# A change to a kernel

A Trainium2 kernel in Tile for eight cores. Each change is traced through the code before it is run; then its result is given, and at the end why.

## The inputs

From the reference program:

~~~python
kernel_name = 'mk_adaln_d1_jaxref_r4_b65933'
~~~

The reference program's inputs, by name, type and shape, before any split over the cores:

~~~text
L0_attn_x: bfloat16 [1, 2048, 512]
L0_attn_Wq: bfloat16 [512, 512]
L0_attn_Wk: bfloat16 [128, 512]
L0_attn_Wv: bfloat16 [128, 512]
L0_attn_Wo: bfloat16 [512, 512]
L0_ffn_router_w: bfloat16 [512, 64]
L0_ffn_router_bias: bfloat16 [64]
L0_ffn_wg: bfloat16 [64, 512, 128]
L0_ffn_wu: bfloat16 [64, 512, 128]
L0_ffn_wd: bfloat16 [64, 128, 512]
L0_ffn_swg: bfloat16 [2, 512, 512]
L0_ffn_swu: bfloat16 [2, 512, 512]
L0_ffn_swd: bfloat16 [2, 512, 512]
L0_c: bfloat16 [1, 512]
L0_wmod: bfloat16 [512, 3072]
~~~

## The kernel

This version passes the check below. Parts that the changes do not touch are left out, as marked.

~~~python
import contextlib
import numpy as np
import ml_dtypes
import concourse.bass as bass
import concourse.tile as tile
from concourse import mybir
from concourse.libnrt import PhysicalAddress, get_dma_mask_from_physical, logical_to_physical_core_id
BF = mybir.dt.bfloat16
F32 = mybir.dt.float32
F16 = mybir.dt.float16
I32 = mybir.dt.int32
ACT = mybir.ActivationFunctionType
OP = mybir.AluOpType
# ... lines 14 to 16 left out
W = 16
X = 8
NX = 8 * X
XU = X
WX = 4
# ... lines 22 to 25 left out
def _tables():
# ... lines 27 to 60 left out
    percore = np.concatenate(
        [msink.reshape(8, 128, 256), ones.reshape(8, 128, 256), keep, pw.reshape(8, 128, NX)],
        axis=2,
    ).astype(bf)
    iw = np.broadcast_to((BIG + np.arange(W))[:, None], (W, 64)).reshape(-1)
    ix = (WX * np.arange(X)[None, None, :] + np.arange(WX)[:, None, None] + 1 + np.zeros((1, 8, 1))).reshape(-1)
    half = np.broadcast_to(np.concatenate([iw, ix])[None], (128, 1024 + NX * WX)).astype(np.float16)
    e = np.arange(64)
    blk = ((e[:, None] // 8 == e[None, :] // 8) & (e[:, None] < e[None, :])).astype(np.float32)
    xc = np.where(np.arange(8)[None, :, None] == (e // 8)[:, None, None], np.arange(X)[None, None, :], -100).reshape(64, NX)
    thr = np.broadcast_to(W + WX * np.arange((128 - W) // WX)[None], (64, (128 - W) // WX))
# ... lines 72 to 74 left out
def kernel(tc, ins, outs):
# ... lines 76 to 87 left out
    NT = (128 - W) // WX
    with (
        tc.sbuf_pool(name="cst", bufs=1) as cst,
        tc.sbuf_pool(name="wrk", bufs=1) as wrk,
        tc.sbuf_pool(name="rot", bufs=2) as rot,
        tc.psum_pool(name="ps", bufs=1) as ps,
        contextlib.ExitStack() as scopes,
    ):
        att_scope = tc.sbuf_pool(name="att", bufs=1)
        att = att_scope.__enter__()
        def psA(name, dt=F32):
            n = 1024 if dt == F32 else 2048
            return ps.tile([128, n], dt, tag="A", bufs=2, name=name)
        def psB(name, dt=F32):
            n = 512 if dt == F32 else 1024
            return ps.tile([128, n], dt, tag="B", bufs=4, name=name)
        nc.scalar.preload_act_table_set("natural_log_exp_and_others")
        wkr = att.tile([128, 2, 512], BF, name="wkr")
        wqr = att.tile([128, 4, 512], BF, tag="wqr", name="wqr")
        wm = [att.tile([128, 4, 512], BF, name="wm%d" % j) for j in range(6)]
# ... lines 108 to 131 left out
        cco = cst.tile([128, 514 + NX], BF, name="cco")
# ... lines 133 to 138 left out
        wor = att.tile([128, 4, 512], BF, name="wor")
# ... lines 140 to 148 left out
        chf = cst.tile([128, 1024 + NX * WX], F16, name="chf")
# ... lines 150 to 152 left out
        ce = cst.tile([64, 64 + NX + NT + 1], F32, name="ce")
        nc.sync.dma_start(out=ce[:], in_=d_e64[:, :])
        blk = ce[:, 0:64]
        xc = ce[:, 64 : 64 + NX]
        thr = ce[:, 64 + NX : 64 + NX + NT]
        elc = ce[:, 64 + NX + NT :]
# ... lines 159 to 179 left out
        mx = [att.tile([128, 128], BF, name="mx%d" % q) for q in range(2)]
# ... lines 181 to 185 left out
        def fill(ap, n):
            for _ in range(n):
                nc.tensor.matmul(ap, lhsT=zero[:, 0:128], rhs=zero[:, 0 : ap.shape[-1]], start=True, stop=True)
        fill(warm[:, 0:512], 13)
# ... lines 190 to 199 left out
        nc.vector.tensor_tensor(out=sc[:], in0=cf[:], in1=rc[:], op=OP.mult)
        shl = wrk.tile([128, 4, 2], BF, name="shl")
        nc.vector.tensor_copy(shl[:, :, 0], sc[:])
        nc.vector.tensor_tensor(out=shl[:, :, 1], in0=sc[:], in1=shl[:, :, 0], op=OP.subtract)
        def mod_mm(pm, n, j, strided):
            for ch in range(4):
                cols = slice(ch, 512, 4) if strided else slice(ch * 128, ch * 128 + 128)
                for k in range(4):
                    nc.tensor.matmul(
                        pm[:, 8 * n + 2 * ch : 8 * n + 2 * ch + 2],
# ... lines 210 to 222 left out
        xn = att.tile([128, 5, 512], BF, name="xn")
        def ln1_stats(t):
            st = rot.tile([128, 6], F32, name="st1", bufs=4)
# ... lines 226 to 228 left out
        def ln1_rstd(a, b):
            lnv = rot.tile([128, 5], F32, name="lnv")
# ... lines 231 to 234 left out
        def ln1_norm_act(t):
            nc.vector.tensor_scalar(
                out=nb1[:, t : t + 1], in0=mv1[:, t, 0:1], scalar1=rs1[:, t : t + 1], scalar2=-1.0, op0=OP.mult, op1=OP.mult
            )
            nc.scalar.activation(xn[:, t, :], xt[:, t, :], ACT.Identity, scale=rs1[:, t : t + 1], bias=nb1[:, t : t + 1])
        def ln1_norm(t, eng):
            n = 32 if t == 4 else 128
            eng.tensor_scalar(
                out=xn[0:n, t, :], in0=xt[0:n, t, :], scalar1=mv1[0:n, t, 0:1], scalar2=rs1[0:n, t : t + 1],
                op0=OP.subtract, op1=OP.mult,
            )
        wqT = att.tile([128, 4, 512], BF, name="wqT")
        hT = att.tile([128, 4, 544], BF, name="hT")
        wkT = att.tile([128, 4, 2, 128], BF, name="wkT")
        def wk_transpose():
# ... lines 250 to 253 left out
            nc.scalar.activation(
                wkT[:].rearrange("p c h n -> p h c n"),
                pt[:].rearrange("p (h n) -> p h n", h=2)[:, :, 0:512].rearrange("p h (c n) -> p h c n", c=4),
                ACT.Copy,
            )
        ph = [psB("pt_h", BF) for c in range(4)]
# ... lines 260 to 272 left out
        fill(warm[:, 0:512], 3)
        h_transpose(2)
        h_transpose(3)
        fill(warm[:, 0:512], 6)
# ... lines 277 to 292 left out
        def wqT_copy(c):
            wo_ = wqT[:, c, :].rearrange("p (g v d) -> p g v d", g=4, v=4)
            wi_ = pwq[:, c * 512 : (c + 1) * 512].rearrange("p (v g d) -> p g v d", g=4, v=4)
            if c < 2:
                nc.scalar.activation(wo_, wi_, ACT.Copy)
            else:
                nc.vector.tensor_copy(wo_, wi_)
        ca = wrk.tile([128, 4], F32, name="ca")
        nc.vector.tensor_scalar(out=ca[:], in0=m1[:, 4:8], scalar1=1.0, scalar2=None, op0=OP.add)
        for c in range(4):
            if c % 2 == 0:
                nc.vector.tensor_scalar(
                    out=hT[:, c, :], in0=ph[c][:, 0:544], scalar1=ca[:, c : c + 1], scalar2=m1[:, c : c + 1], op0=OP.mult, op1=OP.add
                )
            else:
                nc.scalar.activation(hT[:, c, :], ph[c][:, 0:544], ACT.Identity, scale=ca[:, c : c + 1], bias=m1[:, c : c + 1])
        for c in (0, 2, 1, 3):
# ... lines 310 to 316 stand in the diff
        k0 = wrk.tile([128, 1], F32, name="k0")
        nc.vector.tensor_tensor(out=k0[:], in0=pk[:, 512:513], in1=cco[:, 513:514], op=OP.mult)
        nc.scalar.activation(kT[:, 256:512], pk[:, 256:512], ACT.Copy)
        keep = wrk.tile([128, 1], F32, name="keep")
        nc.gpsimd.tensor_copy(keep[:], cco[:, 512:513])
        for n0, n1 in ((0, 256), (512, 544)):
            nc.vector.tensor_scalar(out=kT[:, n0:n1], in0=pk[:, n0:n1], scalar1=keep[:], scalar2=k0[:], op0=OP.mult, op1=OP.add)
        qT = att.tile([128, 4, 256], BF, name="qT")
        for g2 in range(2):
            pq = psB("pq")
            for gg in range(2):
                g = 2 * g2 + gg
                for c in range(4):
                    nc.tensor.matmul(
                        pq[:, gg * 256 : (gg + 1) * 256],
                        lhsT=wqT[:, c, g * 128 : (g + 1) * 128],
                        rhs=hT[:, c, 256:512],
                        start=(c == 0),
                        stop=(c == 3),
                    )
            qo = qT[:, 2 * g2 : 2 * g2 + 2, :].rearrange("p g q -> p (g q)")
            if g2 == 0:
# ... lines 339 to 352 stand in the diff
        x1 = wrk.tile([128, 2, 512], F32, name="x1")
        def max_unit(qt, u, fill=True):
            k2, g = u // 4, u % 4
            pA = psA("pS")
            base = qt * 128
            def s_mm(c0, c1, k0, start, stop):
                for kk in range(2):
                    r = slice(32 * (2 * k2 + kk), 32 * (2 * k2 + kk) + 32)
                    nc.tensor.matmul(
                        pA[:, kk * 512 + c0 : kk * 512 + c1],
                        lhsT=qT[r, g, base : base + 128],
                        rhs=kT[r, k0 : k0 + c1 - c0],
# ... lines 365 to 367 left out
            if fill:
# ... lines 369 to 385 left out
        def max_end(qt, k2):
            pt = psB("pt_m", BF)
            r = slice(64 * k2, 64 * k2 + 64)
            nc.tensor.transpose(pt[r, 0:128], mx[qt][:, r], ident)
            nc.vector.scalar_tensor_tensor(
                out=R[qt][r, :].rearrange("p (g q) -> p g q", g=4),
# ... lines 392 to 395 left out
                op1=OP.mult,
            )
        def exp_unit(qt, u, wide):
# ... lines 399 to 404 left out
            else:
                os = [psB("pSTa")[:], psB("pSTb")[:]]
# ... lines 407 to 409 left out
            for kk in range(2):
                r = slice(32 * (2 * k2 + kk), 32 * (2 * k2 + kk) + 32)
                nc.tensor.matmul(os[kk], lhsT=onesL[r, var, :], rhs=R[qt][r, :], start=False, stop=True)
# ... lines 413 to 417 left out
            if kb != 1:
                sg_ = 1 if kb == 0 else -1
                po = pT[qt][:, kb, 2 * k2 : 2 * k2 + 2, :].rearrange("p a (g q) -> p (a g) q", g=4)
                nc.gpsimd.affine_select(
                    out=po, in_=po, pattern=[[0, 8], [-sg_, 128]], compare_op=OP.is_ge, fill=0.0, base=-1 if kb == 0 else 0,
                    channel_multiplier=sg_,
                )
        def sink_unit(qt):
            pB = psB("pSs")
# ... lines 427 to 431 left out
            for kv in range(4):
                r = slice(32 * kv, 32 * kv + 32)
                nc.tensor.matmul(pB[r, :], lhsT=onesL[r, 0, 0:32], rhs=R[qt][r, :], start=False, stop=False)
# ... lines 435 to 441 left out
        def yz_alloc(qt):
            YZ[qt] = (psB("pY"), psB("pZ"))
        def yz_unit(qt, kb, first, last):
# ... lines 445 to 451 left out
            for kv in range(4):
                r = slice(32 * kv, 32 * kv + 32)
                if kb < 3:
                    nc.tensor.matmul(pY[r, :], lhsT=V[:, qt + kb, r], rhs=pT[qt][:, kb, kv, :], start=first, stop=last)
                else:
                    nc.tensor.matmul(pY[r, :], lhsT=V[r, 4, 0:32], rhs=pTs[qt][r, :], start=first, stop=last)
        def att_out(qt):
            pY, pZ = YZ[qt]
            lz = rot.tile([128, 512], F32, name="lz", bufs=1)
            nc.scalar.activation(lz[:], pZ[:], ACT.Ln)
            rec = rot.tile([128, 512], F32, name="rec", bufs=1)
            nc.scalar.activation(rec[:], lz[:], ACT.Exp, scale=-1.0)
            yT = rot.tile([128, 4, 128], BF, name="yT")
            nc.vector.tensor_tensor(out=yT[:].rearrange("p g q -> p (g q)"), in0=pY[:], in1=rec[:], op=OP.mult)
            return yT
        def wo_transpose(g):
            pt = psB("pt_wo", BF)
            for t in range(4):
                nc.tensor.transpose(pt[:, t * 128 : (t + 1) * 128], wop[:, t, g, :], ident)
            nc.scalar.activation(woT[:, g, :], pt[:, 0:512], ACT.Copy)
        def mod_part(pm, n, j, strided, chs):
            for ch in chs:
                cols = slice(ch, 512, 4) if strided else slice(ch * 128, ch * 128 + 128)
                for k in range(4):
                    nc.tensor.matmul(
                        pm[:, 8 * n + 2 * ch : 8 * n + 2 * ch + 2],
                        lhsT=wm[j][:, k, cols],
                        rhs=shl[:, k, :],
                        start=(k == 0),
                        stop=(k == 3),
                    )
        max_unit(0, 0)
# ... lines 484 to 489 stand in the diff
        nc.gpsimd.tensor_scalar(out=sgn[:], in0=m2[:], scalar1=0.0, scalar2=-0.5, op0=OP.is_ge, op1=OP.add)
        ab = wrk.tile([128, 4], F32, name="ab")
        nc.gpsimd.tensor_tensor(out=ab[:], in0=m2[:], in1=sgn[:], op=OP.mult)
        nc.gpsimd.tensor_scalar(out=ab[:], in0=ab[:], scalar1=0.125, scalar2=4.0, op0=OP.max, op1=OP.mult)
        gab = wrk.tile([128, 4], F32, name="gab")
        nc.gpsimd.tensor_tensor(out=gab[:], in0=ab[:], in1=sgn[:], op=OP.mult)
        pv4 = psB("pv4")
        for c in range(4):
            for kv in range(4):
                r = slice(32 * kv, 32 * kv + 32)
                nc.tensor.matmul(pv4[r, 0:32], lhsT=hT[:, c, 512:544], rhs=wkT[:, c, 1, r], start=(c == 0), stop=(c == 3))
        nc.scalar.activation(V[:, 4, 0:32], pv4[:, 0:32], ACT.Copy)
        woT = wrk.tile([128, 4, 512], BF, tag="woT", name="woT")
        wop = att.tile([128, 4, 4, 128], BF, tag="wqr", name="wop")
        for t in range(4):
            nc.scalar.activation(
                wop[:, t, :, :].rearrange("p g (v d) -> p g v d", v=4),
                wor[:, t, :].rearrange("p (v g d) -> p g v d", v=4, g=4),
                ACT.Copy,
# ... lines 509 to 520 left out
        pgb = psB("pgb")
# ... lines 522 to 539 left out
        gbs = rot.tile([128, 512], F32, tag="rec", bufs=1, name="gbs")
        nc.vector.tensor_scalar(out=gbs[:], in0=pgb[:], scalar1=0.0, scalar2=-0.5, op0=OP.is_ge, op1=OP.add)
        nc.vector.tensor_tensor(out=gb[:], in0=pgb[:], in1=gbs[:], op=OP.mult)
# ... lines 543 to 545 left out
        nc.vector.scalar_tensor_tensor(out=gb[:], in0=gb[:], scalar=0.125, in1=gbs[:], op0=OP.max, op1=OP.mult)
        nc.gpsimd.tensor_scalar(out=gb[:], in0=gb[:], scalar1=4.0, scalar2=None, op0=OP.mult)
        pm3 = psB("pm3")
# ... lines 549 to 556 left out
        exp_unit(0, 5, False)
        mod_part(pm3, 1, 4, True, (2, 3))
        m3 = mod_sum(pm3, 2, "m3")
        sb_ = m3[:, 0:4]
        cb_ = wrk.tile([128, 4], F32, name="cb_")
        nc.vector.tensor_scalar(out=cb_[:], in0=m3[:, 4:8], scalar1=1.0, scalar2=None, op0=OP.add)
        sbh = wrk.tile([128, 4, 2], BF, name="sbh")
        nc.vector.tensor_copy(sbh[:, :, 0], sb_)
        nc.vector.tensor_tensor(out=sbh[:, :, 1], in0=sb_, in1=sbh[:, :, 0], op=OP.subtract)
        rwm = wrk.tile([128, 4, 64], F32, name="rwm")
        for k in range(4):
            nc.gpsimd.tensor_scalar(out=rwm[:, k, :], in0=rwf[:, k, :], scalar1=cb_[:, k : k + 1], scalar2=None, op0=OP.mult)
# ... lines 569 to 576 stand in the diff
        yz_unit(0, 0, True, False)
        max_unit(1, 6, False)
        exp_unit(1, 1, False)
        yz_unit(0, 1, False, False)
        yz_unit(0, 2, False, False)
        max_unit(1, 7, False)
        exp_unit(1, 2, False)
        yz_unit(0, 3, False, True)
        max_end(1, 1)
        psbw = psB("psbw")
        for k in range(4):
            for i in range(2):
# ... lines 589 to 594 left out
        def wd_scale(i, eng):
            eng.tensor_tensor(out=wd[:, i, :], in0=wd[:, i, :], in1=gb[:], op=OP.mult)
        mv2 = wrk.tile([128, 2, 2], F32, name="mv2")
        xn2 = wrk.tile([128, 2, 512], F32, tag="xn2", name="xn2")
        xn2b = wrk.tile([128, 2, 512], BF, name="xn2b")
        h2f = wrk.tile([128, 2, 512], F32, tag="h2f", name="h2f")
        h2b = wrk.tile([128, 4, 256], BF, name="h2b")
        lg = wrk.tile([128, 2, 64], F32, name="lg")
        t8 = wrk.tile([128, 2, 8], F32, name="t8")
        sel = wrk.tile([128, 2, 64], BF, name="sel")
        comb = wrk.tile([128, 2, 64], BF, name="comb")
        rk = wrk.tile([128, 2, 64], F16, name="rk")
        O = wrk.tile([128, 2, 1024], BF, tag="O", name="O")
        rkTb = wrk.tile([64, 2, 128], F32, name="rkTb")
        cnt = wrk.tile([64, 2], BF, name="cnt")
        cnta = wrk.tile([64, 8, 2], BF, name="cnta")
        def wo_x1(qt, yT):
            pO = psB("pO")
# ... lines 613 to 619 stand in the diff
            lnv = rot.tile([128, 1], F32, name="lnv2")
# ... lines 621 to 628 stand in the diff
            pt = psB("pt_h2")
            for c in range(4):
                nc.tensor.transpose(pt[:, c * 128 : (c + 1) * 128], xn2[:, h, c:512:4], identf[:])
            nc.scalar.activation(h2f[:, h, 0:256], pt[:, 0:256], ACT.Copy)
            nc.vector.tensor_copy(h2f[:, h, 256:512], pt[:, 256:512])
            for c in range(4):
                nc.gpsimd.tensor_scalar(
                    out=h2b[:, c, h * 128 : (h + 1) * 128], in0=h2f[:, h, c * 128 : (c + 1) * 128],
                    scalar1=cb_[:, c : c + 1], scalar2=sb_[:, c : c + 1], op0=OP.mult, op1=OP.add,
                )
        nms = {}
        def router_a(h):
            pl = psB("pl")
            for c in range(4):
                nc.tensor.matmul(pl[:, 0:64], lhsT=h2f[:, h, c * 128 : (c + 1) * 128], rhs=rwm[:, c, :], start=(c == 0), stop=(c == 3))
            nc.vector.tensor_tensor(out=lg[:, h, :], in0=pl[:, 0:64], in1=sbw[:], op=OP.add)
            lb = rot.tile([128, 64], F32, name="lb")
            nc.vector.tensor_tensor(out=lb[:], in0=lg[:, h, :], in1=rbias[:], op=OP.add)
            nc.vector.max(t8[:, h, :], lb[:])
            nm = rot.tile([128, 1], F32, name="nm")
            nms[h] = nm
            nc.vector.tensor_scalar(out=sel[:, h, :], in0=lb[:], scalar1=t8[:, h, 3:4], scalar2=None, op0=OP.is_ge)
            nc.vector.tensor_reduce(out=nm[:], in_=lg[:, h, :], axis=AX.X, op=OP.max, negate=True)
        def router_b(h):
            prk = psB("prk")
            nc.tensor.matmul(prk[:, 0:64], lhsT=upper, rhs=sel[:, h, :], start=True, stop=True)
            nc.tensor.matmul(prk[0:64, 64:192], lhsT=sel[:, h, :], rhs=upper, start=True, stop=True)
            nc.tensor.matmul(prk[0:64, 192:193], lhsT=sel[:, h, :], rhs=ones32[:, 0:1], start=True, stop=True)
            nc.vector.tensor_copy(rk[:, h, :], prk[:, 0:64])
            nc.vector.tensor_tensor(
                out=O[:, h, :].rearrange("p (w e) -> p w e", w=W),
                in0=rk[:, h, None, :].to_broadcast([128, W, 64]),
                in1=iota_w.rearrange("p (w e) -> p w e", w=W),
                op=OP.is_equal,
            )
            nc.vector.tensor_copy(rkTb[:, h, :], prk[0:64, 64:192])
            nc.vector.tensor_copy(cnt[:, h : h + 1], prk[0:64, 192:193])
        def weights(h):
            nm = nms[h]
            ee = rot.tile([128, 64], F32, name="ee")
            nc.scalar.activation(ee[:], lg[:, h, :], ACT.Exp, bias=nm[:])
            ew = rot.tile([128, 64], F32, name="ew")
            ss = rot.tile([128, 1], F32, name="ss")
            nc.vector.scalar_tensor_tensor(
                out=ew[:], in0=ee[:], scalar=1.0, in1=sel[:, h, :], op0=OP.mult, op1=OP.mult, accum_out=ss[:]
            )
# ... lines 675 to 682 stand in the diff
        yT0 = att_out(0)
        exp_unit(1, 4, True)
        exp_unit(1, 5, True)
        sink_unit(1)
        wo_x1(0, yT0)
        yz_alloc(1)
        yz_unit(1, 0, True, False)
# ... lines 690 to 696 stand in the diff
        moe = scopes.enter_context(tc.sbuf_pool(name="moe", bufs=1, reuse_waits="tile"))
        XR = [moe.tile([128, 8, 2, 4, W * 4], BF, name="XR%d" % i) for i in range(2)]
        XRx = moe.tile([128, 8, 2, 4, WX * X], BF, name="XRx")
        XS = [moe.tile([128, 8, 2, 4, W * 4], BF, tag="XS%d" % i, name="XS%d" % i) for i in range(2)]
        XSx = moe.tile([128, 8, 2, 4, WX * X], BF, tag="XSx", name="XSx")
        YR = [moe.tile([128, 8, 512], BF, name="YR%d" % i) for i in range(2)]
        YRx = moe.tile([128, X // 2, 512], BF, name="YRx")
        out_scope = tc.collective(
            replica_groups=GROUPS, shared_outs=[XR[0][:], XR[1][:], XRx[:], cnta[:]], sems=6
        )
        cc = out_scope.__enter__()
        def xchg(slot, dst, src, **kw):
            inc = cc.remote_dma_broadcast_einops(dst, src, remote_sem=cc.sems[slot], **kw)
            cc.wait_inc(cc.sems[slot], inc, acquire=[dst])
        asT = wrk.tile([128, 8, 256], BF, name="asT")
        sh0 = [psA("psh0"), psA("psh1")]
        def shared0_mm(s, jj):
            for t, wt in enumerate((swg, swu)):
                for ch in range(4):
                    nc.tensor.matmul(
                        sh0[s][:, t * 512 + jj * 128 : t * 512 + (jj + 1) * 128], lhsT=wt[:, s, ch, jj * 128 : (jj + 1) * 128],
                        rhs=h2b[:, ch, 0:128], start=(ch == 0), stop=(ch == 3),
                    )
        def shared0_act(s):
            sg = rot.tile([128, 512], BF, name="sgs0", bufs=1)
            nc.scalar.activation(sg[:], sh0[s][:, 0:512], ACT.Silu)
            nc.vector.tensor_tensor(
                out=asT[:, 4 * s : 4 * s + 4, 0:128], in0=sh0[s][:, 512:1024].rearrange("p (j n) -> p j n", j=4),
                in1=sg[:].rearrange("p (j n) -> p j n", j=4), op=OP.mult,
            )
        def shared_up(h, j):
            s, jj = j // 4, j % 4
            t = slice(h * 128, h * 128 + 128)
            pg = psB("psh")
            for ch in range(4):
                nc.tensor.matmul(
                    pg[:, 0:128], lhsT=swg[:, s, ch, jj * 128 : (jj + 1) * 128], rhs=h2b[:, ch, t], start=(ch == 0), stop=(ch == 3)
                )
            for ch in range(4):
                nc.tensor.matmul(
                    pg[:, 128:256], lhsT=swu[:, s, ch, jj * 128 : (jj + 1) * 128], rhs=h2b[:, ch, t], start=(ch == 0), stop=(ch == 3)
                )
            sg = rot.tile([128, 128], BF, name="sgs", bufs=3)
            nc.scalar.activation(sg[:], pg[:, 0:128], ACT.Silu)
            nc.vector.tensor_tensor(out=asT[:, j, t], in0=pg[:, 128:256], in1=sg[:], op=OP.mult)
        def evac_mod(dst, src, ch, act):
            if act:
                nc.scalar.activation(dst, src, ACT.Identity, scale=cb_[:, ch : ch + 1], bias=sb_[:, ch : ch + 1])
            else:
                nc.vector.tensor_scalar(
                    out=dst, in0=src, scalar1=cb_[:, ch : ch + 1], scalar2=sb_[:, ch : ch + 1], op0=OP.mult, op1=OP.add
                )
        def dispatch(half, h):
            Ov = O[:, h, :].rearrange("p (w c e) -> p w c e", w=W, c=8)[:, :, :, 4 * half : 4 * half + 4]
            for ch in range(4):
                pd = psB("pd")
                nc.tensor.matmul(pd[:], lhsT=xn2b[:, h, ch:512:4], rhs=Ov, start=True, stop=True)
                evac_mod(
                    XS[half][:, :, h, ch, :].rearrange("p c (w e) -> p w c e", w=W),
                    pd[:].rearrange("p (w c e) -> p w c e", w=W, c=8),
                    ch,
                    ch < 3 if h == 0 else ch % 2 == 0,
                )
        def send(half, h):
            xchg(
                2 * h + half,
                XR[half][:, :, h].rearrange("p r c n -> p r (c n)"),
                XS[half][:, :, h].rearrange("p r c n -> p r (c n)"),
# ... lines 765 to 796 stand in the diff
        OwX = moe.tile([128, 2, X // 2, 128], BF, name="OwX")
        nc.gpsimd.memset(OwX[:], 0.0)
        def spread(h):
            nc.gpsimd.tensor_tensor(
                out=Ow[:, h, :, :].rearrange("p e (c w) -> p w c e", c=8),
                in0=O[:, h, :].rearrange("p (w c e) -> p w c e", w=W, c=8),
                in1=comb[:, h, None, :].to_broadcast([128, W, 64]).rearrange("p w (c e) -> p w c e", c=8),
                op=OP.mult,
            )
        spread(0)
        pc = psB("pt_c", BF)
        for h in range(2):
# ... lines 809 to 811 left out
        def expert_up(u):
            if u < 8:
                half, e4, e = u // 4, u % 4, u
                xv = XR[half][:].rearrange("p r h c (w e) -> p c e (r h) w", e=4)
                pg = psB("pge")
                for ch in range(4):
                    nc.tensor.matmul(pg[:, 0:256], lhsT=wgu[:, e, 0, ch * 128 : (ch + 1) * 128], rhs=xv[:, ch, e4], start=(ch == 0), stop=(ch == 3))
                for ch in range(4):
                    nc.tensor.matmul(pg[:, 256:512], lhsT=wgu[:, e, 1, ch * 128 : (ch + 1) * 128], rhs=xv[:, ch, e4], start=(ch == 0), stop=(ch == 3))
                sg = rot.tile([128, 256], BF, name="sge", bufs=3)
                nc.scalar.activation(sg[:], pg[:, 0:256], ACT.Silu)
                ae = rot.tile([128, 2, 8 * W], BF, name="ae", bufs=3)
                nc.vector.tensor_tensor(
                    out=ae[:].rearrange("p h (r w) -> p r h w", r=8),
                    in0=pg[:, 256:512].rearrange("p (r h w) -> p r h w", r=8, h=2),
                    in1=sg[:].rearrange("p (r h w) -> p r h w", r=8, h=2),
                    op=OP.mult,
                )
                acts[u] = (ae, None)
            else:
                pg = psB("pgx")
                n = 16 * WX
                for q in range(2):
                    xx = 2 * (u - 8) + q
                    xv = XRx[:].rearrange("p r h c (w e) -> p c e (r h) w", e=X)
                    for t in range(2):
                        o = pg[:, (2 * t + q) * n : (2 * t + q + 1) * n]
                        for ch in range(4):
                            c0 = t * 512 + ch * 128
                            nc.tensor.matmul(o, lhsT=gw[xx // 2][:, xx % 2, c0 : c0 + 128], rhs=xv[:, ch, xx], start=(ch == 0), stop=(ch == 3))
                sg = rot.tile([128, 2 * n], BF, name="sgx", bufs=3)
                nc.scalar.activation(sg[:], pg[:, 0 : 2 * n], ACT.Silu)
                ax = rot.tile([128, 2 * n], BF, name="ax", bufs=3)
                nc.vector.tensor_tensor(out=ax[:], in0=pg[:, 2 * n : 4 * n], in1=sg[:], op=OP.mult)
                acts[u] = (ax, None)
# ... lines 847 to 854 left out
        pX = psB("pX0")
# ... lines 856 to 859 left out
        nc.vector.tensor_scalar(
            out=x0[:, 2:3], in0=x0[:, 0:1], scalar1=float(WX), scalar2=float(1 - W - BIG), op0=OP.mult, op1=OP.add
# ... lines 862 to 864 left out
        Sa = wrk.tile([64, NX], F32, name="Sa")
        nc.vector.tensor_scalar(out=Sa[:], in0=xc, scalar1=x0[:, 0:1], scalar2=None, op0=OP.is_ge)
        S = wrk.tile([64, NX], F16, name="S")
        nc.vector.scalar_tensor_tensor(out=S[:], in0=xc, scalar=x0[:, 1:2], in1=Sa[:], op0=OP.is_lt, op1=OP.mult)
        rkT = wrk.tile([64, 256], F16, name="rkT")
        nc.vector.tensor_scalar(out=rkT[:], in0=rkTb[:].rearrange("p h t -> p (h t)"), scalar1=x0[:, 2:3], scalar2=None, op0=OP.add)
        expert_up(0)
        shared0_act(0)
        Ox = wrk.tile([128, 2, NX * WX], BF, name="Ox")
        R2 = wrk.tile([128, 2, NX], F16, name="R2")
        Wx = wrk.tile([128, 2, NX], BF, name="Wx")
        elw = wrk.tile([1, NX], F32, name="elw")
        elp = wrk.tile([1, 1], F32, name="elp")
        eli = wrk.tile([1, 1], I32, name="eli")
        pr2 = psB("pr2")
        for h in range(2):
            nc.tensor.matmul(pr2[:, h * NX : (h + 1) * NX], lhsT=rkT[:, h * 128 : (h + 1) * 128], rhs=S[:], start=True, stop=True)
        for h in range(2):
            nc.tensor.matmul(pr2[:, (2 + h) * NX : (3 + h) * NX], lhsT=combT[:, h * 128 : (h + 1) * 128], rhs=S[:], start=True, stop=True)
        nc.tensor.matmul(pr2[0:1, 4 * NX : 5 * NX], lhsT=elh[:], rhs=S[:], start=True, stop=True)
        nc.tensor.matmul(pr2[0:1, 5 * NX : 5 * NX + 1], lhsT=ovf[:], rhs=one64[:], start=True, stop=True)
        nc.vector.tensor_copy(R2[:].rearrange("p h n -> p (h n)"), pr2[:, 0 : 2 * NX])
        for h in range(2):
            nc.vector.tensor_tensor(
                out=Ox[:, h, :].rearrange("p (w n) -> p w n", w=WX),
                in0=R2[:, h, None, :].to_broadcast([128, WX, NX]),
                in1=iota_x.rearrange("p (w n) -> p w n", w=WX),
                op=OP.is_equal,
            )
        nc.vector.tensor_copy(Wx[:].rearrange("p h n -> p (h n)"), pr2[:, 2 * NX : 4 * NX])
        nc.vector.scalar_tensor_tensor(
            out=elw[:], in0=pr2[0:1, 4 * NX : 5 * NX], scalar=1.0, in1=cco[0:1, 514:], op0=OP.mult, op1=OP.mult, accum_out=elp[:]
        )
        nc.vector.tensor_copy(eli[:], elp[:])
        flg = wrk.tile([1, 1], I32, name="flg")
# ... lines 900 to 905 stand in the diff
        left = wrk.tile([64, 256], BF, name="left")
        fcl = wrk.tile([128, 2, 64], F32, name="fcl")
        with tc.If(flag > 0):
            nc.vector.scalar_tensor_tensor(
                out=left[:], in0=rkTb[:].rearrange("p h t -> p (h t)"), scalar=BIG + W - 0.5, in1=combT[:], op0=OP.is_ge, op1=OP.mult
            )
            nc.vector.scalar_tensor_tensor(
                out=left[:], in0=rkT[:], scalar=XU * WX + 0.5, in1=left[:], op0=OP.is_ge, op1=OP.mult
            )
            pl_ = psB("pt_left", BF)
            for h in range(2):
                nc.tensor.transpose(pl_[:, h * 64 : (h + 1) * 64], left[:, h * 128 : (h + 1) * 128], ident[0:64, 0:64])
            nc.vector.tensor_copy(fcl[:].rearrange("p h e -> p (h e)"), pl_[:, 0:128])
            nc.vector.memset(fF[:], 0.0)
            with tc.For_i(0, 64, 1) as ie:
                fg = fw[:, 0:512].rearrange("p (k f) -> p k f", k=4)
                fu = fw[:, 512:1024].rearrange("p (k f) -> p k f", k=4)
                fd = fw[:, 1024:1536]
                nc.sync.dma_start(out=fg, in_=ins["L0_ffn_wg"][bass.ds(ie, 1), :, :].rearrange("e (p k) f -> p (e k) f", k=4))
                nc.sync.dma_start(out=fu, in_=ins["L0_ffn_wu"][bass.ds(ie, 1), :, :].rearrange("e (p k) f -> p (e k) f", k=4))
                nc.sync.dma_start(out=fd, in_=ins["L0_ffn_wd"][bass.ds(ie, 1), :, :].rearrange("e f d -> f (e d)"))
                pg = psB("pgf")
                for t, wt in enumerate((fg, fu)):
                    for ch in range(4):
                        nc.tensor.matmul(
                            pg[:, t * 256 : (t + 1) * 256], lhsT=wt[:, ch, :], rhs=h2b[:, ch, :], start=(ch == 0), stop=(ch == 3)
                        )
                sg = rot.tile([128, 256], BF, name="sge", bufs=3)
                nc.scalar.activation(sg[:], pg[:, 0:256], ACT.Silu)
                af = rot.tile([128, 2, 8 * W], BF, name="ae", bufs=3)
                nc.vector.tensor_tensor(out=af[:].rearrange("p h n -> p (h n)"), in0=pg[:, 256:512], in1=sg[:], op=OP.mult)
                for h in range(2):
                    pyf = psB("pyf")
                    nc.tensor.matmul(pyf[:], lhsT=af[:, h, :], rhs=fd, start=True, stop=True)
                    nc.vector.scalar_tensor_tensor(
                        out=fF[:, h, :], in0=pyf[:], scalar=fcl[:, h, bass.ds(ie, 1)], in1=fF[:, h, :], op0=OP.mult, op1=OP.add
                    )
# ... lines 943 to 959 stand in the diff
            for q in range(2):
                ov = OwX[:, h, :, :].rearrange("p x (q c t w) -> p q w c x t", q=2, c=8, t=2)[:, q, :, :, :, h]
                nc.gpsimd.tensor_tensor(
                    out=ov,
                    in0=Ox[:, h, :].rearrange("p (w c x q) -> p q w c x", w=WX, c=8, q=2)[:, q],
                    in1=Wx[:, h, None, :].to_broadcast([128, WX, NX]).rearrange("p w (c x q) -> p q w c x", c=8, q=2)[:, q],
                    op=OP.mult,
                )
        gw = [wrk.tile([128, 2, 1024], BF, tag=t, name="gw_" + t) for t in ("woT", "xn2", "h2f", "O")]
        gd = [wrk.tile([128, 5, 512], BF, tag="xt", name="gd0"), moe.tile([128, 4, 512], BF, tag="XSx", name="gd1")]
        wordv = nc.vector.value_load(eli[0:1, 0:1], min_val=0, max_val=8**X - 1)
# ... lines 971 to 979 left out
        def pt_b(h):
            pt = psB("pt_o", BF)
            for e in range(8):
                nc.tensor.transpose(pt[:, e * 128 : (e + 1) * 128], Ow[:, h, e, :], ident)
            nc.scalar.activation(PT[:, h, :, :].rearrange("p e t -> p (e t)"), pt[:], ACT.Copy)
        def pt_c(h):
            ptx = psB("pt_ox", BF)
            for xx in range(X // 2):
                nc.tensor.transpose(ptx[:, xx * 128 : (xx + 1) * 128], OwX[:, h, xx, :], ident)
            nc.scalar.activation(PTx[:, h, :, :].rearrange("p e t -> p (e t)"), ptx[:, 0 : X // 2 * 128], ACT.Copy)
# ... lines 990 to 1000 left out
        def expert_down(u):
            a, ev = acts.pop(u)
            py = psA("py")
            if u < 8:
                half, e4 = u // 4, u % 4
                for h in range(2):
                    nc.tensor.matmul(py[:, h * 512 : (h + 1) * 512], lhsT=a[:, h, :], rhs=wd[:, u, :], start=True, stop=True)
                nc.scalar.activation(YS[half][:, e4, :], py[:, 0:512], ACT.Copy)
                nc.vector.tensor_copy(YS[half][:, 4 + e4, :], py[:, 512:1024])
            else:
                n = 16 * WX
                for q in range(2):
                    nc.tensor.matmul(
                        py[0:n, q * 512 : (q + 1) * 512], lhsT=a[:, q * n : (q + 1) * n], rhs=gd[(2 * (u - 8) + q) // 4][:, (2 * (u - 8) + q) % 4, :], start=True, stop=True
                    )
# ... lines 1016 to 1033 stand in the diff
            if u < X - 3:
                granule_weights(u)
            if u == 2:
                pt_b(0)
            if u == 4:
                pt_b(1)
            if u == 5:
                pt_c(0)
            if u == 6:
                pt_c(1)
            if u == 3:
                xchg(0, YR[0][:], YS[0][:], rearrange=back)
            if u == 7:
# ... lines 1047 to 1054 stand in the diff
                d = slice(c * 256, (c + 1) * 256)
                pf = psB("pf")
                for e in range(8):
                    nc.tensor.matmul(pf[:, 0:256], lhsT=PT[:, h, e, :], rhs=YR[e // 4][:, h * 4 + e % 4, d], start=(e == 0), stop=False)
                for xx in range(X // 2):
                    nc.tensor.matmul(pf[:, 0:256], lhsT=PTx[:, h, xx, :], rhs=YRx[:, xx, d], start=False, stop=(xx == X // 2 - 1))
                nc.vector.tensor_tensor(out=fin[:, h, d], in0=pf[:, 0:256], in1=xs[:, h, d], op=OP.add)
        for arm in tc.SwitchCoreId([mybir.EngineType.Pool]):
            rank = arm.logical % 8
            first = arm.logical - rank
            phys = [logical_to_physical_core_id(first + r, arm.node_id_4, trn_type="TRN2") for r in range(8)]
            root = PhysicalAddress.from_phys(phys[0])
# ... lines 1067 to 1081 left out
~~~

## The check

Each version is built for the chip and then run in the instruction-level simulator with its race detector on. The run must end, and the outputs must be finite and agree with the reference within bounds. A version can fail by a data race, a semaphore race, a deadlock, NaN or inf, wrong values, a read of memory that it has not written, or a refusal by the build. The simulator fills memory that was never written with NaN and refuses most reads of bytes that still belong to an earlier tile. Tile gives a tile its slot at its first write; tiles of one tag take their slots in the order in which the code first writes them, while other ready work may be reordered; a deadlock over slots is found when the kernel is built. The race detector takes semaphore waits and drains, with what follows from them, as order. Queue order serves between TensorE's matmuls and transposes, except in the row-tile case below; on another engine it does not order a compute instruction's write after an earlier compute instruction's read, whatever the distance. It also counts as data races, when nothing orders them, two engines on one PSUM bank and 32-partition quadrant, reads included; two matmuls from different row tiles of one tiling mode into one bank and quadrant; and two Pool instructions in which different Q7 cores both read or both write the same 16 partitions, the cores being counted from each operand's start partition. A wait on an engine's compute instruction covers its earlier compute instructions. Most reads of SBUF or PSUM bytes last written under another tensor's name are refused, padding included.

## Change 1, to the kernel above

~~~diff
--- before.py
+++ after.py
@@ -310,7 +310,7 @@
             wqT_copy(c)
         kT = att.tile([128, 544], BF, name="kT")
         pk = psA("pk")
-        fill(pk[:, 0:512], 4)
+        fill(pk[:, 0:512], 1)
         for n0, n1 in ((0, 512), (512, 544)):
             for c in range(4):
                 nc.tensor.matmul(pk[:, n0:n1], lhsT=wkT[:, c, 0, :], rhs=hT[:, c, n0:n1], start=(c == 0), stop=(c == 3))
@@ -339,14 +339,6 @@
                 nc.vector.tensor_scalar(out=qo, in0=pq[:], scalar1=float(1.0 / np.sqrt(32.0)), scalar2=None, op0=OP.mult)
             else:
                 nc.scalar.activation(qo, pq[:], ACT.Copy, scale=float(1.0 / np.sqrt(32.0)))
-        V = att.tile([128, 5, 128], BF, name="V")
-        pv = psB("pv")
-        for t in range(4):
-            for c in range(4):
-                nc.tensor.matmul(
-                    pv[:, t * 128 : (t + 1) * 128], lhsT=hT[:, c, t * 128 : (t + 1) * 128], rhs=wkT[:, c, 1, :], start=(c == 0), stop=(c == 3)
-                )
-        nc.scalar.activation(V[:, 0:4, :].rearrange("p t n -> p (t n)"), pv[:], ACT.Copy)
         R = [att.tile([128, 512], BF, name="R%d" % q) for q in range(2)]
         pT = [att.tile([128, 3, 4, 512], BF, name="pT%d" % q) for q in range(2)]
         pTs = [att.tile([128, 512], BF, name="pTs%d" % q) for q in range(2)]
@@ -484,6 +476,14 @@
         pm2 = psB("pm2")
         mod_part(pm2, 0, 2, False, (0, 1))
         max_unit(0, 1)
+        V = att.tile([128, 5, 128], BF, name="V")
+        pv = psB("pv")
+        for t in range(4):
+            for c in range(4):
+                nc.tensor.matmul(
+                    pv[:, t * 128 : (t + 1) * 128], lhsT=hT[:, c, t * 128 : (t + 1) * 128], rhs=wkT[:, c, 1, :], start=(c == 0), stop=(c == 3)
+                )
+        nc.scalar.activation(V[:, 0:4, :].rearrange("p t n -> p (t n)"), pv[:], ACT.Copy)
         mod_part(pm2, 0, 2, False, (2, 3))
         m2 = mod_sum(pm2, 1, "m2")
         sgn = wrk.tile([128, 4], F32, name="sgn")
@@ -569,8 +569,8 @@
         sink_unit(0)
         max_unit(1, 4)
         max_end(1, 0)
-        wo_transpose(0)
-        wo_transpose(1)
+        for g in range(4):
+            wo_transpose(g)
         max_unit(1, 5)
         exp_unit(1, 0, False)
         yz_alloc(0)
@@ -613,7 +613,8 @@
             for g in range(4):
                 nc.tensor.matmul(pO[:], lhsT=yT[:, g, :], rhs=woT[:, g, :], start=(g == 0), stop=(g == 3))
             nc.vector.tensor_tensor(out=x1[:, qt, :], in0=pO[:], in1=xt[:, 2 + qt, :], op=OP.add)
-        def ln2(h):
+        rss = {}
+        def ln2_a(h):
             st = rot.tile([128, 6], F32, name="st2")
             nc.vector.bn_stats(st[:], x1[:, h, :])
             nc.vector.bn_aggr(mv2[:, h, :], st[:])
@@ -621,8 +622,10 @@
             nc.scalar.activation(lnv[:], mv2[:, h, 1:2], ACT.Ln, bias=eps[:])
             rs = rot.tile([128, 1], F32, name="rs2")
             nc.scalar.activation(rs[:], lnv[:], ACT.Exp, scale=-0.5)
+            rss[h] = rs
+        def ln2_b(h):
             nc.vector.tensor_scalar(
-                out=xn2[:, h, :], in0=x1[:, h, :], scalar1=mv2[:, h, 0:1], scalar2=rs[:], op0=OP.subtract, op1=OP.mult
+                out=xn2[:, h, :], in0=x1[:, h, :], scalar1=mv2[:, h, 0:1], scalar2=rss[h][:], op0=OP.subtract, op1=OP.mult
             )
             (nc.gpsimd if h == 0 else nc.vector).tensor_copy(xn2b[:, h, :], xn2[:, h, :])
         def h2_transpose(h):
@@ -675,8 +678,6 @@
             rr = rot.tile([128, 1], F32, name="rr")
             nc.vector.reciprocal(rr[:], ss[:])
             nc.vector.tensor_scalar(out=comb[:, h, :], in0=ew[:], scalar1=rr[:], scalar2=None, op0=OP.mult)
-        wo_transpose(2)
-        wo_transpose(3)
         exp_unit(1, 3, True)
         for i in range(5):
             wd_scale(i, nc.vector)
@@ -690,7 +691,8 @@
         yz_unit(1, 1, False, False)
         yz_unit(1, 3, False, False)
         yz_unit(1, 2, False, True)
-        ln2(0)
+        ln2_a(0)
+        ln2_b(0)
         yT1 = att_out(1)
         h2_transpose(0)
         att_scope.__exit__(None, None, None)
@@ -765,32 +767,33 @@
                 rearrange="R p S f -> S p R f",
             )
         wo_x1(1, yT1)
+        ln2_a(1)
         router_a(0)
-        ln2(1)
+        ln2_b(1)
+        router_b(0)
         shared0_mm(0, 0)
-        router_b(0)
         shared0_mm(0, 1)
-        shared0_mm(0, 2)
         h2_transpose(1)
+        router_a(1)
         dispatch(0, 0)
         send(0, 0)
         for i in range(5, 8):
             wd_scale(i, nc.gpsimd)
-        router_a(1)
         dispatch(1, 0)
         router_b(1)
         send(1, 0)
         xchg(4, cnta[:], cnt[:], repeat="R p f -> S p R f")
+        shared0_mm(0, 2)
+        shared0_mm(0, 3)
+        dispatch(0, 1)
+        send(0, 1)
+        dispatch(1, 1)
+        send(1, 1)
         weights(0)
         weights(1)
         nc.scalar.preload_act_table_set("silu_and_others")
         for jj in range(4):
             shared0_mm(1, jj)
-        shared0_mm(0, 3)
-        dispatch(0, 1)
-        send(0, 1)
-        dispatch(1, 1)
-        send(1, 1)
         PT = moe.tile([128, 2, 8, 128], BF, name="PT")
         PTx = moe.tile([128, 2, X // 2, 128], BF, name="PTx")
         Ow = moe.tile([128, 2, 8, 128], BF, name="Ow")
@@ -900,6 +903,18 @@
         nc.vector.tensor_copy(flg[:], pr2[0:1, 5 * NX : 5 * NX + 1])
         expert_up(1)
         shared0_act(1)
+        expert_up(2)
+        for h in range(2):
+            for ch in range(4):
+                pd = psB("pdx")
+                nc.tensor.matmul(pd[:, 0 : NX * WX], lhsT=xn2b[:, h, ch:512:4], rhs=Ox[:, h, :], start=True, stop=True)
+                evac_mod(
+                    XSx[:, :, h, ch, :].rearrange("p c (w e) -> p w c e", w=WX),
+                    pd[:, 0 : NX * WX].rearrange("p (w c e) -> p w c e", w=WX, c=8),
+                    ch,
+                    ch % 2 == 0,
+                )
+        xchg(5, XRx[:].rearrange("p r h c n -> p r (h c n)"), XSx[:].rearrange("p r h c n -> p r (h c n)"), rearrange="R p S f -> S p R f")
         flag = nc.values_load(flg[0:1, 0:1], min_val=0, max_val=64)
         fw = wrk.tile([128, 2048], BF, tag="woT", name="fw")
         fF = wrk.tile([128, 2, 512], F32, tag="xn2", name="fF")
@@ -943,17 +958,6 @@
             for h in range(2):
                 nc.vector.tensor_tensor(out=fF[:, h, :], in0=fF[:, h, :], in1=gb[:], op=OP.mult)
                 nc.vector.tensor_tensor(out=x1[:, h, :], in0=x1[:, h, :], in1=fF[:, h, :], op=OP.add)
-        for h in range(2):
-            for ch in range(4):
-                pd = psB("pdx")
-                nc.tensor.matmul(pd[:, 0 : NX * WX], lhsT=xn2b[:, h, ch:512:4], rhs=Ox[:, h, :], start=True, stop=True)
-                evac_mod(
-                    XSx[:, :, h, ch, :].rearrange("p c (w e) -> p w c e", w=WX),
-                    pd[:, 0 : NX * WX].rearrange("p (w c e) -> p w c e", w=WX, c=8),
-                    ch,
-                    ch % 2 == 0,
-                )
-        xchg(5, XRx[:].rearrange("p r h c n -> p r (h c n)"), XSx[:].rearrange("p r h c n -> p r (h c n)"), rearrange="R p S f -> S p R f")
         spread(1)
         out_scope.__exit__(None, None, None)
         for h in range(2):
@@ -1016,18 +1020,23 @@
                 nc.scalar.activation(YSx[:, 0, u - 8, :], py[0:n, 0:512], ACT.Copy)
                 nc.vector.tensor_copy(YSx[:, 1, u - 8, :], py[0:n, 512:1024])
         xs = wrk.tile([128, 2, 512], F32, name="xs")
-        def shared_down(h):
-            pO = psB("pshd")
+        pshd = {}
+        def shared_down_a(h):
+            pO = pshd[h] = psB("pshd")
             for j in range(8):
                 nc.tensor.matmul(pO[:], lhsT=asT[:, j, h * 128 : (h + 1) * 128], rhs=swd[:, j, :], start=(j == 0), stop=(j == 7))
+        def shared_down_b(h):
+            pO = pshd[h]
             tmp = rot.tile([128, 512], F32, name="shtmp", bufs=1)
             nc.vector.tensor_tensor(out=tmp[:], in0=pO[:], in1=gb[:], op=OP.mult)
             nc.vector.tensor_tensor(out=xs[:, h, :], in0=tmp[:], in1=x1[:, h, :], op=OP.add)
         back = "R (S w) x d -> S (R w) x d"
         NU = 8 + X // 2
         for u in range(NU):
-            if u + 2 < NU:
+            if 2 < u + 2 < NU:
                 expert_up(u + 2)
+            if u == NU - 1:
+                shared_down_a(0)
             expert_down(u)
             if u < 6:
                 shared_up(1, 2 + u)
@@ -1047,8 +1056,9 @@
                 xchg(1, YR[1][:], YS[1][:], rearrange=back)
         for q in range(2):
             xchg(2, YRx[64 * q : 64 * q + 64], YSx[:, q], rearrange=back)
-        for h in range(2):
-            shared_down(h)
+        shared_down_a(1)
+        shared_down_b(0)
+        shared_down_b(1)
         fin = wrk.tile([128, 2, 512], BF, name="fin")
         for h in range(2):
             for c in range(2):
~~~

### Trace

1. The diff, hunk by hunk.
- `fill(pk[:, 0:512], 4)` becomes 1: fewer zero matmuls into one bank of the "A" tile `pk`.
- V and `pv` (tag "B") move from before `R` to after `max_unit(0, 1)`.
- `wo_transpose(0..3)` all run after `max_end(1, 0)`; calls 2 and 3 leave the place before `exp_unit(1, 3, True)`.
- `ln2` splits into `ln2_a` and `ln2_b`, joined by `rss[h]` (tag "rs2").
- Call sites: `ln2_a(1)` comes before `router_a(0)`; `router_b(0)`, `router_a(1)`, `shared0_mm(0, 2..3)`, `dispatch(.,1)` and `send(.,1)` move.
- `expert_up(2)` and the XSx dispatch with `xchg(5, ...)` move before `flag`, hence before `tc.If(flag > 0)`.
- `shared_down` splits, with `pshd(0)` taken at u = NU-1; the loop skips `expert_up(2)` by `2 < u + 2`.

2. Fill count. The filler matmuls multiply zeros with `start=True, stop=True`. The first real matmul into each `n0:n1` has `start=(c == 0)`, so it clears the bits and overwrites. `pk[:, 512:544]` lies in the second bank and starts its own group. Nothing depends on the number of fillers.

3. V moved. Could anything read V before it is written? The printed readers are `yz_unit` (`lhsT=V[:, qt + kb, r]`, `V[r, 4, 0:32]`), called first at `yz_unit(0, 0, True, False)`. The writer of `V[:, 4, 0:32]` is the activation after `pv4`, which follows the moved block. Sources `hT` and `wkT` are `att` tiles with their own names, still open. On tag "B", `pm2` is live across `pv`, making two of four slots; `pv` is freed by the V copy. The printed order closes this.

4. `wo_transpose(2)` and `(3)` earlier. `wop` is filled for t = 0..3 right after its allocation, far above the new site, and `woT` is a single tile first written by g = 0. Each call takes a "B" tile and its activation frees it. The next long-lived pair, `yz_alloc(0)`, comes later. First read of `woT[:, 2..3]` is `wo_x1(0, yT0)`, which follows.

5. `ln2` split. `rs2` has the pool's two slots; `rss[0]` is read at once by `ln2_b(0)`, `rss[1]` after `router_a(0)`. `x1[:, 1, :]` is written by `wo_x1(1, yT1)` before `ln2_a(1)`. `router_a(0)` touches only `h2f`, `rwm`, `lg`, `lb`, `t8`, `sel`, `nm`. `xn2[:, 1]` comes before `h2_transpose(1)`. Correct data order.

6. Router and dispatch order. `router_a(1)` reads `h2f[:, 1]`, written by `h2_transpose(1)` on the line above. `nm` has two slots, held by h = 0 and 1 until `weights`. `dispatch(0, 1)` reads `O[:, 1]`, written by `router_b(1)` earlier. `cnt` gets both columns before `xchg(4, ...)`. The order of exchanges is still slots 0, 1, 4, 2, 3, 5, one semaphore each. `shared0_mm(0, jj)` finishes each group before the next `start`, and `sh0` occupies the two "A" slots until `shared0_act`, as both calls still precede `py`.

7. XSx dispatch earlier. `Ox` is written in the `is_equal` loop above, `xn2b` much earlier, XSx is first written by `evac_mod`, and `gd[1]` (same tag) is created later. The exchange is still inside `out_scope`. No fault in data order.

8. `expert_up(2)` earlier. It executes `ae = rot.tile([128, 2, 8 * W], BF, name="ae", bufs=3)` and stores `acts[2] = (ae, None)`. Which tiles of that tag are live at the `If`? `expert_up(0)`, `(1)` and `(2)` fill all three slots. Their readers are only the matmuls of `expert_down(u)`, which pops `acts`, and this is called in the `for u in range(NU)` loop, after the `If`.

9. Does the `If` body need a slot of that tag? It has `af = rot.tile([128, 2, 8 * W], BF, name="ae", bufs=3)`, written by the `tensor_tensor` on `pg[:, 256:512]`. Is the tag the name or the variable? `mx`, `pT` and the six `wm` tiles are each made under one variable, without a tag, in a pool with `bufs=1`, and are live together; `gbs` asks for `tag="rec"` where `rec` has only a name. So the name is the tag, and `af` shares the three slots of "ae".

10. Slot count by hand. Before the change: `expert_up(0)` takes slot 0, `(1)` slot 1, `af` slot 2; the body's matmuls to `pyf` free it, and `expert_up(2)` at u = 0 follows. After: slots 0, 1, 2 belong to experts 0, 1, 2. `af` is the fourth tile and needs slot 0, freed by the two matmuls of `expert_down(0)`, later in the code. The `If` is scheduled as a unit, with nothing from outside interleaved, so the release cannot occur inside it.

11. Could `expert_down(0)` be hoisted before the `If`? It depends only on `ae`, `wd`, and "A" slots. Ready work may be reordered, but moving later instructions across a control-flow block is not shown by any line. Whether the flag is zero at run time does not matter, since slots are assigned when the kernel is built. "sge" is no problem: each `sg` is freed by the multiply right behind it.

12. `shared_down`. `pshd(0)` is written at u = 11 and held while `expert_down(11)` uses "A"; `pshd(1)` takes a second "B" slot, and the multiplies free both before `pf`. `asT[:, 7, 128:]` is written at u = 5. `shtmp` with one slot is released in order. This is sound.

13. Weighing. All moved data has its writer ahead of its reader. The single fault is on tag "ae": three live tiles, a fourth first write inside the `If`, its release behind the `If`. It should be found while building, before any run. The forecast is a slot deadlock; the remaining doubt is hoisting by the scheduler.

Verdict before the run: it deadlocks (chance of passing: 9 in 100).

### Result

The version deadlocked.

~~~text
concourse.bass_interp.DeadlockException: Deadlock detected!
Tile ae_1483 (needed by I-1449, BassTileConditionalBlock from kernel.py::923) is waiting for a slot of tag 'ae' (without tag= or offset=, a tile's tag is its name) of pool 'rot' (bufs=3); all of that tag's slots are held by ae_1350, ae_1387, ae_1403.
If the tiles on a line above must be live at the same time, raise bufs= for their tag or give some of them another tag.
Core 0, ins I-1495, InstTensorTensor from kernel.py::803 deadlocked waiting for instruction I-1449, BassTileConditionalBlock from kernel.py::923 to start in instruction I-1495
Core 0, ins I-1496, InstTensorTensor from kernel.py::966 deadlocked waiting for instruction I-1495, InstTensorTensor from kernel.py::803 to start in instruction I-1496
Core 0, ins I-1497, InstTensorTensor from kernel.py::966 deadlocked waiting for instruction I-1496, InstTensorTensor from kernel.py::966 to start in instruction I-1497
Core 0, ins I-1498, InstTensorTensor from kernel.py::966 deadlocked waiting for instruction I-1497, InstTensorTensor from kernel.py::966 to start in instruction I-1498
Core 0, ins I-1507, InstTensorLoad from kernel.py::974 deadlocked waiting for instruction I-1449, BassTileConditionalBlock from kernel.py::923 to start in instruction I-1507
Core 0, ins I-1509, InstRegisterAlu from kernel.py::974 deadlocked waiting for instruction I-1507, InstTensorLoad from kernel.py::974 to start in instruction I-1509
Core 0, ins I-1511, InstRegisterAlu from kernel.py::974 deadlocked waiting for instruction I-1509, InstRegisterAlu from kernel.py::974 to start in instruction I-1511
Core 0, ins I-1513, InstRegisterAlu from kernels/tile_o
~~~

## Trying a fix

Steps 8 to 10 found this: ae_1350, ae_1387 and ae_1403 are the tiles of experts 0, 1 and 2, and ae_1483 is `af`, needed by conditional block I-1449. `af` needs another slot; `sgs0`, finished after `shared0_act(1)`, supplies one without new SBUF.

~~~diff
--- before.py
+++ after.py
@@ -948,5 +948,5 @@
                 sg = rot.tile([128, 256], BF, name="sge", bufs=3)
                 nc.scalar.activation(sg[:], pg[:, 0:256], ACT.Silu)
-                af = rot.tile([128, 2, 8 * W], BF, name="ae", bufs=3)
+                af = rot.tile([128, 2, 8 * W], BF, tag="sgs0", name="af", bufs=1)
                 nc.vector.tensor_tensor(out=af[:].rearrange("p h n -> p (h n)"), in0=pg[:, 256:512], in1=sg[:], op=OP.mult)
                 for h in range(2):
~~~

The last printed tile of `sgs0` is released by the multiply in `shared0_act(1)`, ahead of the `If`, and `af` takes 512 of its 1024 bytes per partition. Experts 0 to 2 keep the three `ae` slots. One slot suffices because both `pyf` matmuls finish with `af` inside each iteration. The remaining risk is a fault among the other moves that the build stop hid, or a left-out user of `sgs0`; both look small. Chance of passing: 87 in 100.

The patched version passed the check.

The run confirms that `af` finds a slot once it leaves "ae", and that the left-out lines caused no failure. It does not show whether the fallback ran, and the patched version was not run on a chip. The patch cures the fault for the check and keeps the whole change. The body of `tc.For_i` is written once, so `af` is one tile in one slot with either tag. The moves were not tested alone.

## Why change 1 failed

The message states the deciding rule: a tile without `tag=` or `offset=` has its name as tag, whichever variable holds it. Slots are handed out while the kernel is built, and a release that is scheduled behind the conditional block cannot serve a tile inside it. Before the change, only two experts stood ahead of the block, which left one of the three slots for `af`.

On a chip. The build stops while the instructions are being ordered, so no program exists and nothing reaches a chip.

The trace in hindsight. Steps 8 to 10 decided it, with step 9 inferring the name-as-tag rule that the message states. Step 6 stands: `send(half, h)` uses `2 * h + half`, so the order of exchanges is 0, 1, 4, 2, 3, 5, as it says. One sentence of step 5 is false: `router_a(0)` does not touch only the tiles listed, since it also reads `sbw` and `rbias` and takes the "B" tile `pl`. Neither half of `ln2` touches these, so the step's conclusion holds. Step 11's "only" is false too: `expert_down(0)` also writes `YS[0]`, though the two matmuls that release its `ae` tile do not. That step left open whether `expert_down(0)` could be hoisted before the `If`; in this build the block found no slot, so that doubt is settled here. Steps 3 to 7 and 12 find no second fault; the patched version leaves those moves as they are and passed. Step 2 rests on printed lines, apart from the filling of `zero`, which is not shown; its conclusion needs only `start=(c == 0)`.

To carry over. When a call that takes a rotating tile is moved ahead of a `tc.If` whose body takes just one tile of the same tag, count the tiles of that tag whose release stays behind the block, with name as tag where none is given: they must leave at least one of `bufs` for the body.
